# A change to a kernel

A Trainium2 kernel in raw Bass. Each change is traced through the code before it is run; then its result is given, and at the end why.

## The inputs

From the reference program:

~~~python
kernel_name = 'mk_xattn_ffn_d4_seqx_r8_e91ff7'
~~~

The reference program's inputs, by name, type and shape:

~~~text
x: float32 [128, 64, 128]
ctx_1024: float32 [128, 64, 128]
mask_Bx1xSxS2_if1: int32 [128, 1, 64, 64]
mask_Bx1x1xS2_bk0: bool [128, 1, 1, 64]
mask_Bx1xSxS2_ik1: int32 [128, 1, 64, 64]
mask_BxSxS2_ik1: int32 [128, 64, 64]
L0_xattn_W_q: float32 [128, 128]
L0_xattn_b_q: float32 [128]
L0_xattn_W_k: float32 [128, 128]
L0_xattn_b_k: float32 [128]
L0_xattn_W_v: float32 [128, 128]
L0_xattn_b_v: float32 [128]
L0_xattn_W_o: float32 [128, 128]
L0_xattn_b_o: float32 [128]
L0_ffn_gate_w: float32 [128, 8]
L0_ffn_gate_b: float32 [8]
L0_ffn_expert_w: float32 [8, 128, 128]
L0_ffn_expert_b: float32 [8, 128]
L1_xattn_Wq: float32 [128, 128]
L1_xattn_Wk: float32 [128, 128]
L1_xattn_Wv: float32 [128, 128]
L1_xattn_Wo: float32 [128, 128]
L1_xattn_rel_bias: float32 [16, 32]
L1_ffn_gate_w: float32 [2, 128]
L1_ffn_w1: float32 [2, 128, 512]
L1_ffn_b1: float32 [2, 512]
L1_ffn_w2: float32 [2, 512, 128]
L1_ffn_b2: float32 [2, 128]
L1_ffn_sw1: float32 [128, 512]
L1_ffn_sb1: float32 [512]
L1_ffn_sw2: float32 [512, 128]
L1_ffn_sb2: float32 [128]
L2_xattn_Wq: float32 [128, 128]
L2_xattn_bq: float32 [128]
L2_xattn_Wk: float32 [128, 128]
L2_xattn_bk: float32 [128]
L2_xattn_Wv: float32 [128, 128]
L2_xattn_bv: float32 [128]
L2_xattn_Wo: float32 [128, 128]
L2_xattn_bo: float32 [128]
L2_ffn_router_w: float32 [7, 128]
L2_ffn_routing_bias: float32 [7]
L2_ffn_sw1: float32 [352, 128]
L2_ffn_sw2: float32 [128, 352]
L2_ffn_sw3: float32 [352, 128]
L2_ffn_ew1: float32 [7, 352, 128]
L2_ffn_ew2: float32 [7, 128, 352]
L2_ffn_ew3: float32 [7, 352, 128]
L3_xattn_gamma: float32 [128]
L3_xattn_beta: float32 [128]
L3_ffn_Wq: float32 [4, 128, 128]
L3_ffn_bq: float32 [4, 128]
L3_ffn_Wk: float32 [4, 128, 128]
L3_ffn_bk: float32 [4, 128]
L3_ffn_Wv: float32 [4, 128, 128]
L3_ffn_bv: float32 [4, 128]
L3_ffn_Wg1: float32 [128, 128]
L3_ffn_bg1: float32 [128]
L3_ffn_Wg2: float32 [128, 4]
L3_ffn_bg2: float32 [4]
L3_ffn_Wo: float32 [128, 128]
L3_ffn_bo: float32 [128]
~~~

## The kernel

This version passes the check below. Parts that the changes do not touch are left out, as marked.

~~~python
from contextlib import ExitStack
import itertools
import math
import numpy as np
import concourse.bass as bass
from concourse import mybir
ALU = mybir.AluOpType
ACT = mybir.ActivationFunctionType
AX = mybir.AxisListType
F32 = mybir.dt.float32
F32R = mybir.dt.float32r
BF16 = mybir.dt.bfloat16
I32 = mybir.dt.int32
U8 = mybir.dt.uint8
P = 128
S = 64
B2 = 2
H = 16
DH = P // H
# ... lines 20 to 25 stand in the diff
        if last is not None:
            n = min(n, last)
        if n <= 0:
            return
    eng.wait_ge(sem, n)
def run_steps(eng, count, depth, ring, step):
    for i in range(count + depth):
# ... lines 33 to 43 left out
def allocate(c, nc, ctx, NT):
    c.nc, c.NT = nc, NT
    c.sb = lambda name, shape, dt=F32: ctx.enter_context(nc.sbuf_tensor(name, shape, dt))
# ... lines 47 to 51 left out
    c.ident = c.sb("ident", [P, P])
    c.ident_bf = c.sb("ident_bf", [P, P], BF16)
    c.head_of_row = c.sb("head_of_row", [P, 4])
    c.batch_of_row = c.sb("batch_of_row", [P, P], BF16)
def load_x(c, x_dram, parts, sems, rel=None, first=None):
    NT = c.NT
# ... lines 58 to 60 left out
    with ExitStack() as ctx:
# ... lines 62 to 90 left out
        def _(pool):
            run = chain(pool, made)
            run(pool.memset(c.ident[:, :], 0.0))
            run(pool.affine_select(out=c.ident[:, :], in_=c.ident[:, :], compare_op=ALU.not_equal, fill=1.0,
                                   base=0, pattern=[[-1, P]], channel_multiplier=1))
            run(pool.tensor_copy(c.ident_bf[:, :], c.ident[:, :]))
# ... lines 97 to 136 left out
def spread_relative(sp, rel, spread):
    for b in range(B2):
        sp.dma_start(rel["bias"][S * b:S * b + S, :, :],
                     bass.AP(rel["scratch"].tensor, 0, [[1, S], [2 * S, H], [1, S]])).then_inc(spread, 16)
def split_relative(pool, rel, spread, made):
    bias, high, parts = rel["bias"], rel["high"], rel["parts"]
    pool.wait_ge(spread, 16 * B2)
    pool.tensor_copy(parts[0:S, :, :], bias[0:S, :, :]).then_inc(made, 1)
    pool.tensor_copy(high[S:P, :, :], bias[S:P, :, :]).then_inc(made, 1)
    pool.wait_ge(made, 2)
    pool.tensor_tensor(parts[S:P, :, :], bias[S:P, :, :], high[S:P, :, :], ALU.subtract).then_inc(made, 1)
    pool.wait_ge(made, 3)
class Scales:
    def __init__(self, c, name, sems, den=None, times=None, tiles=None):
        self.tiles = slice(0, tiles or c.NT)
# ... lines 152 to 185 left out
    def scalar(self, act):
        c = self.c
        if self.times is not None:
            dst, src, factor = self.times
            act.activation(dst, src, ACT.Copy, scale=factor).then_inc(self.times_made, 1)
# ... lines 191 to 208 left out
def attention(c, name, sems, w, mask=None, key_mask=False, rel=None, scale=1.0, ctxT=None, q_bias=None, k_bias=None,
              v_bias_col=None, out_bias=None, moe=None, out=None, late=(), times=None, ready=None, gates=None,
              split=None):
    nc, NT = c.nc, c.NT
    DEPTH = 8
    masked = mask is not None
    with ExitStack() as ctx:
        sb = lambda n, shape, dt=F32: ctx.enter_context(nc.sbuf_tensor(f"{name}_{n}", shape, dt))
        pb = lambda n, shape: ctx.enter_context(nc.psum_tensor(f"{name}_{n}", shape, F32))
        sem = lambda n: sems(f"{name}_{n}")
        xhat = sb("xhat", [P, RING, P])
        xT = sb("xT", [P, RING, P])
# ... lines 221 to 224 left out
        ctx_sb = None if moe else sb("ctxT", [P, RING, P])
# ... lines 226 to 230 left out
        less = sb("less_max", [P, 2, H, S])
        PT = sb("probs_T", [P, 2, 8, P])
# ... lines 233 to 237 left out
            M_raw = sb("mask_raw", [P, RING, MC, S], U8 if key_mask else I32)
            Mb = sb("mask_bias", [P, RING, MC, S], BF16)
        psS = pb("S", [P, 4, 512])
# ... lines 241 to 243 left out
        psO = pb("O", [P, 512])
        ON, Y = 256, 256
        ctx_loaded = [] if moe else [sem(f"ctx_loaded{r}") for r in range(RING)]
        mask_loaded = [sem(f"mask_loaded{r}") for r in range(RING)] if masked else []
        xhat_made, xT_done, xT_kept = sem("xhat_made"), sem("xT_done"), sem("xT_kept")
        qk_done, qk_kept, v_done, v_kept = sem("qk_done"), sem("qk_kept"), sem("v_done"), sem("v_kept")
        wide_made, mask_made, s_done = sem("wide_made"), sem("mask_made"), sem("s_done")
        max_made, less_made = sem("max_made"), sem("less_made")
        pt0_done, pt1_done, pt0_kept, pt1_kept = sem("pt0_done"), sem("pt1_done"), sem("pt0_kept"), sem("pt1_kept")
        o_done, rden_made, on_made = sem("o_done"), sem("rden_made"), sem("on_made")
# ... lines 254 to 258 left out
        if split:
            W = split[0].shape[1]
# ... lines 261 to 279 left out
        def _(sp):
            def step(i, r):
# ... lines 282 to 290 left out
                for u, s in at(i, r, 0):
                    if not moe:
                        wait(sp, v_done, u - 3)
                        sp.dma_start(ctx_sb[:, s, :], ctxT[:, bass.ds(u * P, P)]).then_inc(ctx_loaded[s], 16)
                    if masked:
                        wait(sp, mask_made, u - 3)
                        for g in range(4):
                            if key_mask:
                                sp.dma_start(M_raw[32 * g:32 * g + B2, s, 0, :], mask[bass.ds(u * B2, B2), :]
                                             ).then_inc(mask_loaded[s], 16)
                            else:
                                sp.dma_start(M_raw[32 * g:32 * g + 32, s, :, :],
                                             mask[bass.ds(u * P, P), :].rearrange("(c i) k -> i c k", c=4)
                                             ).then_inc(mask_loaded[s], 16)
# ... lines 305 to 323 left out
        def _(pool):
# ... lines 325 to 331 left out
            def step(i, r):
                if masked:
                    for u, s in at(i, r, 2):
                        wait(pool, mask_loaded[s], turns(u, s, 64))
                        wait(pool, s_done, u - 3)
# ... lines 337 to 339 left out
                for u, s in at(i, r, 3):
                    wait(pool, qk_kept, u + 1)
                    wait(pool, s_done, u - 3)
# ... lines 343 to 368 left out
        def _(pe):
            def transposed(u, s, half):
                for gj in range(4):
                    h = 8 * half + 2 * gj
                    mm = pe.transpose(psPT[:, P * gj:P * gj + P],
                                      less[:, s % 2, h:h + 2, :].rearrange("p h k -> p (h k)"), c.ident[:, :])
                return mm
            def step(i, r):
# ... lines 377 to 379 left out
                for u, s in at(i, r, 4):
# ... lines 381 to 385 left out
                    for b in range(B2):
                        for h in range(2):
# ... lines 388 to 390 left out
                            mm = pe.matmul(o.rearrange("p (g d) -> p g d", d=DH), src[:, b * S:b * S + S],
                                           wv.rearrange("k (g h d) -> k g h d", g=8, h=2)[:, :, h, :],
                                           start=b == 0, stop=True, skip_group_check=True)
                    mm.then_inc(v_done, 1)
                for u, s in at(i, r, 4):
# ... lines 396 to 416 left out
                    for g in range(4):
                        for b in range(B2):
                            mm = pe.matmul(psS[S * b:S * b + S, g, 0:256],
# ... lines 420 to 422 left out
                    mm.then_inc(s_done, 1)
                for u, s in at(i, r, 1):
# ... lines 425 to 427 left out
                    pe.transpose(psTY[:, 0:P], xhat[:, s, :], c.ident[:, :]).then_inc(xT_done, 1)
                for u, s in at(i, r, 7):
                    wait(pe, on_made, u + 1)
                    pe.transpose(psO[:, ON:ON + P], On[:, s, :], c.ident[:, :]).then_inc(oT_done, 1)
# ... lines 432 to 435 left out
                for u, s in at(i, r, 2):
# ... lines 437 to 441 left out
                    if moe:
                        wait(pe, wc_made, u + 1)
                        for o in (0, P):
                            for b in range(B2):
                                mm = pe.matmul(psQKV[:, o + S * b:o + S * b + S], Wc[:, s, b, o:o + P],
                                               xT[:, s, S * b:S * b + S], start=o == 0 and b == 0, stop=True,
                                               skip_group_check=True)
                    else:
                        pe.matmul(psQKV[:, 0:P], w["q"][:, 0, :], xT[:, s, :], start=True, stop=True,
                                  skip_group_check=True)
                        mm = pe.matmul(psQKV[:, P:2 * P], w["k"][:, 0, :], ctx_sb[:, s, :], start=False, stop=True,
                                       skip_group_check=True)
                    mm.then_inc(qk_done, 1)
                for u, s in at(i, r, 6):
# ... lines 456 to 458 left out
                    for gj in range(8):
                        for q in (0, 2, 1, 3):
                            rows = slice(32 * q, 32 * q + 32)
                            mm = pe.matmul(psO[rows, 18 * gj:18 * gj + 18], PT[:, s % 2, gj, rows],
# ... lines 463 to 465 left out
                    mm.then_inc(o_done, 1)
                for u, s in at(i, r, 7):
# ... lines 468 to 470 left out
                    pe.matmul(psTY[:, Y:Y + P], oT[:, s, :], w["o"][:, :], start=True, stop=True,
                              skip_group_check=True).then_inc(y_done, 1)
# ... lines 473 to 477 left out
        def _(act):
            if scales:
                scales.scalar(act)
            def step(i, r):
# ... lines 482 to 486 left out
                for u, s in at(i, r, 4):
# ... lines 488 to 490 left out
                    wait(act, o_done, u - 3)
# ... lines 492 to 501 left out
                for u, s in at(i, r, 7):
# ... lines 503 to 512 left out
                    else:
                        act.activation(oT[:, s, :], psO[:, ON:ON + P], ACT.Copy).then_inc(oT_kept, 1)
                if not moe:
                    for u, s in at(i, r, 1):
                        wait(act, xT_done, u + 1)
                        wait(act, qk_done, u - 3)
                        act.activation(xT[:, s, :], psTY[:, 0:P], ACT.Copy).then_inc(xT_kept, 1)
                for u, s in at(i, r, 5):
                    wait(act, o_done, u - 1)
# ... lines 522 to 524 left out
                for u, s in at(i, r, 2):
                    wait(act, qk_done, u + 1)
                    wait(act, s_done, u - 3)
                    wait(act, wide_made, u - 3)
                    qd, kd = still, flat
                    if moe:
                        for b in range(B2):
                            cols = slice(S * b, S * b + S)
                            act.activation(qd[:, s, cols], psQKV[:, cols], ACT.Identity, scale=scale,
                                           bias=moe["q_bias"][:, bass.ds(B2 * u + b, 1)])
                            last = act.activation(kd[:, s, cols], psQKV[:, P + S * b:P + S * b + S], ACT.Identity,
                                                  bias=moe["k_bias"][:, bass.ds(B2 * u + b, 1)])
                        last.then_inc(qk_kept, 1)
                    elif q_bias is not None:
                        scales.ready(act, u, True)
                        act.activation(qd[:, s, :], psQKV[:, 0:P], ACT.Identity, scale=scale, bias=q_bias)
                        act.activation(kd[:, s, :], psQKV[:, P:2 * P], ACT.Identity, bias=k_bias).then_inc(qk_kept, 1)
                    else:
                        act.activation(qd[:, s, :], psQKV[:, 0:P], ACT.Copy)
                        act.activation(kd[:, s, :], psQKV[:, P:2 * P], ACT.Copy).then_inc(qk_kept, 1)
# ... lines 545 to 645 left out
def linear_attention(c, name, sems, w, mask, scale, ctxT, q_bias, k_bias, v_bias, out_bias, times):
    nc, NT = c.nc, c.NT
    DEPTH = 8
    FILL = 1e-9
    with ExitStack() as ctx:
        sb = lambda n, shape, dt=F32: ctx.enter_context(nc.sbuf_tensor(f"{name}_{n}", shape, dt))
        pb = lambda n, shape: ctx.enter_context(nc.psum_tensor(f"{name}_{n}", shape, F32))
        sem = lambda n: sems(f"{name}_{n}")
        xhat, xT = sb("xhat", [P, RING, P]), sb("xT", [P, RING, P])
        ctx_sb = sb("ctxT", [P, RING, P])
# ... lines 656 to 658 left out
        M_raw = sb("mask_raw", [P, RING, S], I32)
        W = sb("weights", [P, RING, H, S])
        X, mark = sb("X", [P, 2, P]), sb("mark", [P, 1])
        psS, psX = pb("S", [P, 4, 512]), pb("psX", [P, B2, 512])
        psTQK, psVY = pb("TQK", [P, 512]), pb("VY", [P, 512])
        Q, K, Y = P, 2 * P, P
        ctx_loaded = [sem(f"ctx_loaded{r}") for r in range(RING)]
        mask_loaded = [sem(f"mask_loaded{r}") for r in range(RING)]
        cleared, xhat_made, xT_done, xT_kept = sem("cleared"), sem("xhat_made"), sem("xT_done"), sem("xT_kept")
        v_done, v_kept, qk_done, qk_kept = sem("v_done"), sem("v_kept"), sem("qk_done"), sem("qk_kept")
        wide_made, s_done = sem("wide_made"), sem("s_done")
# ... lines 670 to 707 left out
        def _(pe):
            def step(i, r):
# ... lines 710 to 714 left out
                for u, s in at(i, r, 4):
                    wait(pe, wide_made, u + 1)
                    for g in range(4):
                        for b in range(B2):
                            mm = pe.matmul(psS[S * b:S * b + S, g, 0:256],
# ... lines 720 to 732 left out
                for u, s in at(i, r, 2):
                    wait(pe, v_kept, u)
                    wait(pe, ctx_loaded[s], turns(u, s))
                    pe.matmul(psVY[:, 0:P], ctx_sb[:, s, :], w["v"][:, 0, :], start=True, stop=True,
                              skip_group_check=True).then_inc(v_done, 1)
                for u, s in at(i, r, 6):
# ... lines 739 to 741 left out
                    pe.matmul(psVY[:, Y:Y + P], X[:, s % 2, :], w["o"][:, :], start=True, stop=True,
                              skip_group_check=True).then_inc(y_done, 1)
                for u, s in at(i, r, 2):
                    wait(pe, xT_kept, u + 2, NT)
                    pe.matmul(psTQK[:, K:K + P], w["k"][:, 0, :], ctx_sb[:, s, :], start=True, stop=True,
                              skip_group_check=True)
                    pe.matmul(psTQK[:, Q:Q + P], w["q"][:, 0, :], xT[:, s, :], start=False, stop=True,
                              skip_group_check=True).then_inc(qk_done, 1)
                for u, s in at(i, r, 5):
                    if u >= NT - 3:
                        wait(pe, v_kept, u + 1)
                    for j in range(4):
                        for g in range(4):
                            for b in range(B2):
                                mm = pe.matmul(psX[32 * g:32 * g + 32, b, 0:S],
# ... lines 757 to 853 left out
class Front:
    def __init__(self, c, name, ctx, sems, extra=0):
        nc = c.nc
        self.c = c
        self.xhat = ctx.enter_context(nc.sbuf_tensor(name + "_xhat", [P, 2, GT, P + extra], F32))
        self.xh = ctx.enter_context(nc.sbuf_tensor(name + "_xh", [P, 2, N4], F32R))
        self.xl = ctx.enter_context(nc.sbuf_tensor(name + "_xl", [P, 2, N4], F32R))
        self.psT = ctx.enter_context(nc.psum_tensor(name + "_psT", [P, N4], F32))
# ... lines 862 to 902 left out
        mm = pe.matmul(psR[WIDE * j:WIDE * j + WIDE, 0:P], wide[:, :], xT[:, P * j:P * j + P], start=True, stop=True,
                       skip_group_check=True, tile_position=(0, WIDE * j))
    return mm
def gate_logits(c, name, sems, gate, bias, E, r):
    nc, NT, NG = c.nc, c.NT, c.NT // GT
    with ExitStack() as ctx:
        xT = ctx.enter_context(nc.sbuf_tensor(name + "_xT", [P, 2, N4], F32))
# ... lines 910 to 993 left out
def chosen_gates(c, name, sems, k, gate, bias, expert_w, expert_b, rel, E=8, THRESHOLD=0.1):
    nc, NT, NG = c.nc, c.NT, c.NT // GT
    CT = P // E
    CG, NC = CT // GT, NT // CT
    STEPS = NG + 8
    with ExitStack() as ctx:
        sb = lambda n, shape, dt=F32: ctx.enter_context(nc.sbuf_tensor(f"{name}_{n}", shape, dt))
        sem = lambda n: sems(f"{name}_{n}")
        staged = sb("staged", [P, E, P])
        xhat, xT, red = sb("xhat", [P, 2, GT, P]), sb("xT", [P, 2, N4]), sb("red", [P, 2, CT])
        psT = ctx.enter_context(nc.psum_tensor(name + "_psT", [P, 2, N4], F32))
        psL = ctx.enter_context(nc.psum_tensor(name + "_psL", [P, NC, N4], F32))
        psR = ctx.enter_context(nc.psum_tensor(name + "_psR", [P, N4], F32))
        wide, rowsT = sb("gate_wide", [P, WIDE]), sb("rows_T", [P, 2, P])
        widened, r_done, r_kept = sem("widened"), sem("r_done"), sem("r_kept")
        psW = ctx.enter_context(nc.psum_tensor(name + "_psW", [P, N4], F32))
# ... lines 1010 to 1087 left out
        def _(dve):
            scales.vector(dve)
            run = chain(dve, gates)
            for i in range(STEPS):
# ... lines 1092 to 1108 left out
                for q in chunk(i, CG + 3):
                    L, R = logits(q), red[:, q % 2, :]
# ... lines 1111 to 1118 left out
                for q in chunk(i, CG + 5):
                    L, R = logits(q), red[:, q % 2, :]
# ... lines 1121 to 1124 left out
                for q in chunk(i, CG + 6):
                    L, R = logits(q), red[:, q % 2, :]
# ... lines 1127 to 1134 left out
def soft_moe(c, name, sems, k, later, E=8, HALF=4):
    nc, NT = c.nc, c.NT
    NP, CT = NT // 2, P // E
    with ExitStack() as ctx:
        sem = lambda n: sems(f"{name}_{n}")
        psA = ctx.enter_context(nc.psum_tensor(name + "_psA", [P, 2, HALF, P], F32))
        psD = ctx.enter_context(nc.psum_tensor(name + "_psD", [P, 4, HALF, P], F32))
        psB = ctx.enter_context(nc.psum_tensor(name + "_psB", [P, 2, GT, P], F32))
        parts = ctx.enter_context(nc.sbuf_tensor(name + "_parts", [P, 4, HALF, P], F32))
# ... lines 1144 to 1229 left out
def routed_relu(c, name, sems, gd, w1, b1, w2, out_bias, sorted_x=None, HC=4):
    nc, NT, NG = c.nc, c.NT, c.NT // GT
    UNITS = 3 * HC
    with ExitStack() as ctx:
        f = Front(c, name, ctx, sems)
        sb = lambda n, shape, dt=F32: ctx.enter_context(nc.sbuf_tensor(f"{name}_{n}", shape, dt))
        pb = lambda n, shape: ctx.enter_context(nc.psum_tensor(f"{name}_{n}", shape, F32))
        sem = lambda n: sems(f"{name}_{n}")
# ... lines 1238 to 1241 left out
        psD, psH, psY, psO = pb("D", [P, N4]), pb("H", [P, 2, N4]), pb("Y", [P, 2, N4]), pb("O", [P, N4])
# ... lines 1243 to 1245 left out
        used, y_done, y_kept, o_done = sem("used"), sem("y_done"), sem("y_kept"), sem("o_done")
# ... lines 1247 to 1251 left out
        at = steps_of(NG)
# ... lines 1253 to 1260 left out
        def _(pe):
            def second(u, s, q):
# ... lines 1263 to 1265 left out
                mm = products(pe, psY[:, s, :], w2[0][:, q, :], w2[1][:, q, :], hh[:, q % 3, :], hl[:, q % 3, :],
                              first=q == 0, last=q == UNITS - 1)
                mm.then_inc(used, 1)
            def step(i, r):
                for q in range(UNITS):
# ... lines 1271 to 1283 left out
                    for u, s in at(i, r, 2):
                        if q < 3:
                            second(u, s, q + UNITS - 3)
                        if q == 4:
                            wait(pe, y_kept, u + 1)
                            wait(pe, summed, u * GT)
                            for k in range(GT):
                                mm = pe.transpose(psO[:, P * k:P * k + P], ysb[:, s, P * k:P * k + P],
                                                  c.ident[:, :])
                            mm.then_inc(o_done, 1)
# ... lines 1294 to 1302 left out
        def _(act):
            def step(i, r):
                for q in range(UNITS):
# ... lines 1306 to 1312 left out
                    for u, s in at(i, r, 2):
                        if q == 2:
                            wait(act, used, u * UNITS + UNITS)
                            wait(act, o_done, u - 1)
                            act.activation(ysb[:, s, :], psY[:, s, :], ACT.Identity, bias=out_bias).then_inc(y_kept, 1)
                    for u, s in at(i, r, 0):
                        if q == 0:
                            wait(act, f.xT_done, u - 1)
                        for k in ((0,), (1, 2), (), (3,))[q] if q < 4 else ():
                            t = u * GT + k
                            last = act.activation(f.xhat[:, s, k, :], c.x[:, t, :], ACT.Identity,
                                                  bias=c.nmr[:, bass.ds(t, 1)], scale=c.rstd[:, bass.ds(t, 1)])
# ... lines 1325 to 1352 left out
        def _(dve):
            def step(i, r):
                for q in range(UNITS):
# ... lines 1356 to 1364 left out
                    for u, s in at(i, r, 2):
                        if q == 7:
                            wait(dve, o_done, u + 1)
# ... lines 1368 to 1395 left out
def clear_sorted(sp, sorted_x, zero, spare, cleared, PARTS=4):
# ... lines 1397 to 1403 left out
def route_tokens(c, name, sems, r, E):
    nc, NT = c.nc, c.NT
    NR = r.groups
    MOST = -(-NT * P // N4)
    with ExitStack() as ctx:
        sb = lambda n, shape, dt=F32: ctx.enter_context(nc.sbuf_tensor(f"{name}_{n}", shape, dt))
        sem = lambda n: sems(f"{name}_{n}")
# ... lines 1411 to 1414 left out
        before, one = sb("before", [P, P], BF16), sb("one", [P, P], BF16)
# ... lines 1416 to 1419 left out
        psW = ctx.enter_context(nc.psum_tensor(name + "_psW", [P, NT * E], F32))
# ... lines 1421 to 1425 left out
        L = c.logits[:, :, 0:E]
# ... lines 1427 to 1458 left out
        def _(dve):
# ... lines 1460 to 1470 left out
            dve.tensor_copy(r.own[:, :], psI[:, 0:1]).then_inc(own_kept, 1)
# ... lines 1472 to 1506 left out
def swiglu(c, name, sems, r, IP, E):
    nc, NT = c.nc, c.NT
# ... lines 1509 to 1512 left out
    with ExitStack() as ctx:
        f = Front(c, name, ctx, sems, 1)
        sb = lambda n, shape, dt=F32: ctx.enter_context(nc.sbuf_tensor(f"{name}_{n}", shape, dt))
        pb = lambda n, shape: ctx.enter_context(nc.psum_tensor(f"{name}_{n}", shape, F32))
        sem = lambda n: sems(f"{name}_{n}")
# ... lines 1518 to 1522 left out
        psA, psG, psY, psO = pb("A", [P, 2, N4]), pb("G", [P, 2, N4]), pb("Y", [P, 2, N4]), pb("O", [P, N4])
        a_done, a_kept, h_made = sem("a_done"), sem("a_kept"), sem("h_made")
        hh_made, hl_made, used = sem("hh_made"), sem("hl_made"), sem("used")
        y_kept, o_done, o_kept = sem("y_kept"), sem("o_done"), sem("o_kept")
# ... lines 1527 to 1532 left out
        at = steps_of(NG)
# ... lines 1534 to 1567 left out
        def _(pool):
# ... lines 1569 to 1576 left out
            def step(i, r_):
                for q in range(IC):
# ... lines 1579 to 1588 left out
                    if q == 1:
                        for g, u, s in own_at(i, r_, 2):
# ... lines 1591 to 1593 left out
                            pool.tensor_copy(token[:, g % TR, :], f.xhat[:, s, :, P].bitcast(I32)
# ... lines 1595 to 1607 left out
        def _(pe):
            def step(i, r_):
                for q in range(IC):
                    for u, s in at(i, r_, 2):
# ... lines 1612 to 1619 left out
                        for ps, o in ((psA, 0), (psG, IP)):
                            cols = slice(o + q * P, o + q * P + P)
                            mm = products(pe, ps[:, z, :], wu_h[:, cols], wu_l[:, cols], f.xh[:, s, :], f.xl[:, s, :])
                        mm.then_inc(a_done, 1)
                    for u, s in at(i, r_, 3):
# ... lines 1625 to 1628 left out
                        cols = slice(2 * IP + q * P, 2 * IP + q * P + P)
                        products(pe, psY[:, s, :], wu_h[:, cols], wu_l[:, cols], hh[:, q, :], hl[:, q, :],
                                 first=q == 0, last=q == IC - 1).then_inc(used, 1)
                    if q == 1:
                        for u, s in at(i, r_, 1):
# ... lines 1634 to 1636 left out
                            for k in range(GT):
                                src = f.xhat[:, s, k, 0:P] if routed(u) else r.xhat[:, u * GT + k, 0:P]
                                mm = pe.transpose(f.psT[:, P * k:P * k + P], src, c.ident[:, :])
                            mm.then_inc(f.xT_done, 1)
                        for u, s in at(i, r_, 4):
                            wait(pe, y_kept, u + 1)
                            wait(pe, o_kept, u)
                            for k in range(GT):
                                mm = pe.transpose(psO[:, P * k:P * k + P], yT[:, s, P * k:P * k + P], c.ident[:, :])
                            mm.then_inc(o_done, 1)
            run_all(pe, step)
        @block.scalar
        def _(act):
            def step(i, r_):
                for q in range(IC):
# ... lines 1652 to 1656 left out
                    for u, s, p in before(i, r_, q):
# ... lines 1658 to 1660 left out
                        act.activation(hh[:, p, :], h[:, p, :], ACT.Copy).then_inc(hh_made, 1)
                    if q == 0:
                        for u, s in at(i, r_, 4):
                            wait(act, used, u * IC + IC)
                            wait(act, o_done, u - 1)
                            act.activation(yT[:, s, :], psY[:, s, :], ACT.Copy).then_inc(y_kept, 1)
# ... lines 1667 to 1672 left out
        def _(dve):
            def step(i, r_):
# ... lines 1675 to 1689 left out
                for g, u, s in own_at(i, r_, 4):
                    wait(dve, o_done, u + 1)
                    wait(dve, y_stored[s], (g - s) * 8 * GT)
                    dve.tensor_copy(y_out[:, s].rearrange("p t d -> p (t d)"), psO[:, :]).then_inc(o_kept, 1)
                for u, s in shared_at(i, r_, 4):
                    wait(dve, o_done, u + 1)
                    for k in range(GT):
                        t = u * GT + k
                        last = dve.scalar_tensor_tensor(out=c.x[:, t, :], in0=psO[:, P * k:P * k + P],
# ... lines 1699 to 1704 left out
class RootScales:
# ... lines 1706 to 1738 left out
    def seed(self, dve, n):
        self.behind(dve, n, 3)
        dve.tensor_scalar(self.root.bitcast(I32), self.var.bitcast(I32), -0.5, float(0x5F3759DF), ALU.mult, ALU.add
# ... lines 1742 to 1758 left out
def gather_attention(c, name, sems, r, ctx_dram, ctxT, mask, gamma, beta, scale):
    nc, NT = c.nc, c.NT
    GR, GO = 8, 16
    LAST = 20
    with ExitStack() as octx:
        o_all = octx.enter_context(nc.sbuf_tensor(name + "_o_all", [P, NT, P + 1], F32))
        with ExitStack() as ctx:
            sb = lambda n, shape, dt=F32: ctx.enter_context(nc.sbuf_tensor(f"{name}_{n}", shape, dt))
# ... lines 1767 to 1776 stand in the diff
            new_tmp = sb("new_tmp", [P, 5, GO])
            psX, psS, psP, psO = (pb("X", [P, 2, 512]), pb("S", [P, 2, 512]), pb("P", [P, 2, 512]),
# ... lines 1779 to 1785 stand in the diff
            mb_made, s_done, max_made = sem("mb_made"), sem("s_done"), sem("max_made")
            p_made, pT_done, pT_kept, o_done = sem("p_made"), sem("pT_done"), sem("pT_kept"), sem("o_done")
            o_kept, o_stats, o_scales = sem("o_kept"), sem("o_stats"), sem("o_scales")
            x_based, o_normed, o_normed_dve, o_scaled = (sem("x_based"), sem("o_normed"), sem("o_normed_dve"),
                                                         sem("o_scaled"))
            x_new, x_new_stats, new_scales = sem("x_new"), sem("x_new_stats"), sem("new_scales")
            groups = lambda v, size: lambda u: v[:, u:u + size]
            of_x = RootScales(name + "_x", sems, lambda u: xs, tmp, groups(c.rstd, GR), groups(c.nmr, GR), scales_made,
# ... lines 1794 to 1802 left out
            def group_at(i, lag, size=GR):
# ... lines 1804 to 1808 left out
            def turns(u):
                return (u // RING + 1) * 16
            @block.sync
            def _(sp):
                for i in range(-2 * GR, NT + LAST):
                    for u, n in group_at(i, -2 * GR):
                        sp.dma_start(r.xhat[:, u:u + GR, 0:P],
# ... lines 1816 to 1822 stand in the diff
                        wait(sp, s_done, u - 3)
# ... lines 1824 to 1834 stand in the diff
                        x4 = c.x[:, u:u + GT, :]
                        pool.tensor_tensor(x4, x4, beta.unsqueeze(1).broadcast_to([P, GT, P]), ALU.add
                                           ).then_inc(x_based, 1)
                    for u, n in four_at(i, 43):
                        pool.wait_ge(o_normed, (n + 1) * (GT - 1))
                        pool.wait_ge(o_normed_dve, n + 1)
                        x4, o4 = c.x[:, u:u + GT, :], o_all[:, u:u + GT, 0:P]
                        pool.tensor_tensor(o4, o4, gamma.unsqueeze(1).broadcast_to([P, GT, P]), ALU.mult
                                           ).then_inc(o_scaled, 1)
                        pool.wait_ge(o_scaled, n + 1)
                        pool.wait_ge(x_based, n + 1)
                        pool.tensor_tensor(x4, x4, o4, ALU.add).then_inc(x_new, 1)
# ... lines 1847 to 1880 stand in the diff
                        pe.transpose(psX[:, u % 2, 0:P], xhat[:, s, :], c.ident[:, :]).then_inc(xT_done, 1)
            @block.scalar
            def _(act):
                for i in range(NT + 40):
# ... lines 1885 to 1891 stand in the diff
                        wait(act, s_done, u - 3)
                        act.activation(xT[:, s, :], psX[:, u % 2, 0:P], ACT.Copy).then_inc(xT_kept, 1)
# ... lines 1894 to 1900 stand in the diff
                    for u, s in at(i, 11):
                        wait(act, scales_made, u // GR + 1)
                        wait(act, xT_done, u - 3)
                        act.activation(xhat[:, s, :], c.x[:, u, :], ACT.Identity, bias=c.nmr[:, u:u + 1],
                                       scale=c.rstd[:, u:u + 1]).then_inc(xhat_made, 1)
                    for u, s in at(i, 39):
                        if u % GT == GT - 1:
                            continue
                        wait(act, o_scales, u // GO + 1)
                        act.activation(o_all[:, u, 0:P], o_all[:, u, 0:P], ACT.Identity, bias=o_nmr[:, u:u + 1],
                                       scale=o_rstd[:, u:u + 1]).then_inc(o_normed, 1)
            @block.vector
            def _(dve):
                for i in range(NT + 47):
                    for u, n in group_at(i, 8):
                        wait(dve, x_stats, u + GR)
# ... lines 1917 to 1923 left out
                    for which, lag, size in ((of_x, 9, GR), (of_o, 37, GO), (of_new, 61, GO)):
                        for u, n in group_at(i, lag, size):
                            which.squared(dve, n, 0)
                    for which, lag, size in ((of_x, 10, GR), (of_o, 38, GO), (of_new, 62, GO)):
                        for u, n in group_at(i, lag, size):
                            which.refined(dve, u, n, 1)
                    for u, s in at(i, 0):
                        if u % GR == 0:
                            dve.wait_ge(y_loaded[u // GR], 16)
# ... lines 1933 to 1935 left out
                    for which, lag, size in ((of_x, 8, GR), (of_o, 36, GO), (of_new, 60, GO)):
                        for u, n in group_at(i, lag, size):
                            which.between(dve, n)
                    for which, lag, size in ((of_x, 9, GR), (of_o, 37, GO), (of_new, 61, GO)):
                        for u, n in group_at(i, lag, size):
                            which.scaled(dve, n, 0)
                    for which, lag, size in ((of_x, 10, GR), (of_o, 38, GO), (of_new, 62, GO)):
# ... lines 1943 to 1947 left out
                    for which, lag, size in ((of_x, 8, GR), (of_o, 36, GO), (of_new, 60, GO)):
                        for u, n in group_at(i, lag, size):
                            which.total(dve, n)
                    for which, lag, size in ((of_x, 9, GR), (of_o, 37, GO), (of_new, 61, GO)):
                        for u, n in group_at(i, lag, size):
                            which.refined(dve, u, n, 0)
                    for which, lag, size in ((of_x, 10, GR), (of_o, 38, GO), (of_new, 62, GO)):
                        for u, n in group_at(i, lag, size):
                            which.scaled(dve, n, 2)
                    for u, s in at(i, 0):
                        wait(dve, x_summed, u + 1)
                        dve.bn_stats(xs[:, u % GR, :], c.x[:, u, :]).then_inc(x_stats, 1)
                    for which, lag, size in ((of_x, 8, GR), (of_o, 36, GO), (of_new, 60, GO)):
                        for u, n in group_at(i, lag, size):
                            which.variance(dve, n)
                    for which, lag, size in ((of_x, 9, GR), (of_o, 37, GO), (of_new, 61, GO)):
                        for u, n in group_at(i, lag, size):
                            which.squared(dve, n, 1)
                    for which, lag, size in ((of_x, 10, GR), (of_o, 38, GO), (of_new, 62, GO)):
                        for u, n in group_at(i, lag, size):
                            which.refined(dve, u, n, 2)
# ... lines 1969 to 1975 stand in the diff
                            which.seed(dve, n)
                    for which, lag, size in ((of_x, 9, GR), (of_o, 37, GO), (of_new, 61, GO)):
                        for u, n in group_at(i, lag, size):
                            which.scaled(dve, n, 1)
                    for which, lag, size in ((of_x, 10, GR), (of_o, 38, GO), (of_new, 62, GO)):
                        for u, n in group_at(i, lag, size):
# ... lines 1982 to 1989 stand in the diff
                        wait(dve, o_scales, u // GO + 1)
                        dve.tensor_scalar(o_all[:, u, 0:P], o_all[:, u, 0:P], o_rstd[:, u:u + 1], o_nmr[:, u:u + 1],
                                          ALU.mult, ALU.add).then_inc(o_normed_dve, 1)
                    for u, s in at(i, 44):
                        wait(dve, x_new, u // GT + 1)
                        dve.bn_stats(c.stats[:, u, :], c.x[:, u, :]).then_inc(x_new_stats, 1)
                dve.wait_ge(new_scales, NT // GO)
def gate_constants(pool, moe, made, E):
# ... lines 1998 to 2000 left out
    for b in range(B2):
        for half in range(B2):
            run(pool.memset(moe["mean_of"][S * half:S * half + S, b:b + 1], 1.0 / S if half == b else 0.0))
# ... lines 2004 to 2007 left out
def mixture_gates(c, name, sems, wg1, bg1, wg2, bg2, bias_w, moe, scale, E=4, TOP_K=2):
    nc, NT = c.nc, c.NT
    NB = B2 * NT
    with ExitStack() as ctx:
        sb = lambda n, shape, dt=F32: ctx.enter_context(nc.sbuf_tensor(f"{name}_{n}", shape, dt))
        pb = lambda n, shape: ctx.enter_context(nc.psum_tensor(f"{name}_{n}", shape, F32))
        sem = lambda n: sems(f"{name}_{n}")
        mean_of, every, mean_rstd, earlier, place = (moe[n] for n in ("mean_of", "every", "mean_rstd", "earlier",
                                                                       "place"))
# ... lines 2017 to 2021 left out
        at, last, first = sb("at", [NB, E]), sb("last", [NB, 1]), sb("first", [NB, 1])
        two, part = sb("two", [NB, 2]), sb("part", [NB, E])
        psP, psH, psL, psW, psB = (pb("P", [P, 512]), pb("Hd", [P, 512]), pb("L", [P, 512]), pb("W", [P, 512]),
# ... lines 2025 to 2034 left out
        def _(dve):
# ... lines 2036 to 2045 left out
            run(dve.tensor_reduce(red[:, :], lg[:, :], AX.X, ALU.max))
# ... lines 2047 to 2049 left out
            run(dve.tensor_tensor(tie[:, :, :], other, mine, ALU.is_equal))
            run(dve.tensor_tensor(tie[:, :, :], tie[:, :, :], earlier[:, :, :], ALU.mult))
            run(dve.tensor_tensor(pair[:, :, :], pair[:, :, :], tie[:, :, :], ALU.add))
            run(dve.tensor_reduce(rank[:, :], pair[:, :, :], AX.X, ALU.add))
# ... lines 2054 to 2056 left out
            run(dve.tensor_reduce(last[:, :], at[:, :], AX.X, ALU.max))
            run(dve.tensor_reduce(first[:, :], at[:, :], AX.X, ALU.add))
# ... lines 2059 to 2062 left out
            run(dve.tensor_reduce(red[:, :], w[:, :], AX.X, ALU.add))
# ... lines 2064 to 2066 left out
            for j, where in enumerate((first, last)):
                run(dve.scalar_tensor_tensor(out=part[:, :], in0=place[:, :], scalar=where[:, 0:1], in1=w[:, :],
                                             op0=ALU.is_equal, op1=ALU.mult))
                run(dve.tensor_reduce(two[:, j:j + 1], part[:, :], AX.X, ALU.add))
            dve.tensor_copy(two[:, :], two[:, :]).then_inc(two_made, 1)
            dve.wait_ge(at_spread, 1)
            run(dve.tensor_copy(moe["at"][:, :, :].rearrange("p j b -> p (j b)"), psA[:, 0:2 * NB]))
            dve.wait_ge(two_spread, 1)
            run(dve.tensor_copy(moe["two"][:, :, :].rearrange("p j b -> p (j b)"), psP[:, 0:2 * NB]))
# ... lines 2076 to 2082 left out
        def _(pe):
            pe.wait_ge(spread_made, 1)
            pe.matmul(psP[:, 0:P], mean_nmr[:, :, :, :].rearrange("p q k b -> p (q k b)"), every[:, :], start=True,
                      stop=False, skip_group_check=True)
            pe.wait_ge(spread_made, 2)
            for t in range(NT):
                q = t % 4
                mm = pe.matmul(psP[32 * q:32 * q + 32, 0:P], mean_rstd[:, 32 * t:32 * t + 32], c.x[:, t, :],
                               start=False, stop=t >= NT - 4, skip_group_check=True, tile_position=(0, 32 * q))
            mm.then_inc(pooled_done, 1)
            pe.wait_ge(rows_kept, 1)
            pe.transpose(psW[:, 0:P], rows[:, :], c.ident[:, :]).then_inc(turned, 1)
# ... lines 2095 to 2099 left out
            for j, where in enumerate((first, last)):
                mm = pe.matmul(psA[:, j * NB:(j + 1) * NB], where[:, 0:1].broadcast_to([NB, P]), c.ident[0:NB, 0:NB],
                               start=True, stop=True, skip_group_check=True)
            mm.then_inc(at_spread, 1)
            pe.wait_ge(two_made, 1)
            for j in range(2):
                mm = pe.matmul(psP[:, j * NB:(j + 1) * NB], two[:, j:j + 1].broadcast_to([NB, P]),
                               c.ident[0:NB, 0:NB], start=True, stop=True, skip_group_check=True)
            mm.then_inc(two_spread, 1)
            pe.wait_ge(w_made, 1)
            pe.transpose(psW[0:E, 0:NB], w[:, :], c.ident[0:NB, 0:NB]).then_inc(pe_done, 1)
            pe.wait_ge(wT_made, 1)
            for j in range(3):
                mm = pe.matmul(psB[:, j * P:j * P + NB], bias_w[:, j, :], wT[:, :], start=j == 0, stop=True,
                               skip_group_check=True)
            mm.then_inc(pe_done, 1)
        @block.scalar
        def _(act):
            act.wait_ge(pooled_done, 1)
            act.activation(rows[:, :], psP[:, 0:P], ACT.Copy).then_inc(rows_kept, 1)
            act.wait_ge(turned, 1)
            act.activation(pooled[:, :].rearrange("p (k q b) -> p q k b", q=4, b=B2),
                           psW[:, 0:P].rearrange("p (q k b) -> p q k b", q=4, b=B2), ACT.Copy).then_inc(act_done, 1)
            act.wait_ge(pe_done, 1)
            act.activation(hidden[:, :], psH[:, 0:NB], ACT.Relu, bias=bg1).then_inc(act_done, 1)
            act.wait_ge(exp_in, 1)
            act.activation(lg[:, :], lg[:, :], ACT.Exp).then_inc(act_done, 1)
def store_x(c, out, sems):
    NT = c.NT
# ... lines 2129 to 2142 left out
def program(nc, a, out, NT, stages):
    with ExitStack() as outer:
# ... lines 2145 to 2159 left out
            def sb(n, shape, dt=F32):
                return ctx.enter_context(nc.sbuf_tensor(f"{name}_w_{n}", shape, dt))
# ... lines 2162 to 2174 left out
            def sb(n, shape, dt=F32):
                return c.sb(f"{name}_w_{n}", shape, dt)
# ... lines 2177 to 2195 left out
                   "bias": sb("rel_bias", [P, H, S]), "high": sb("rel_high", [P, H, S], F32R),
# ... lines 2197 to 2249 left out
            moe = {"two": sb("two", [P, 2, B2 * NT]), "at": sb("at", [P, 2, B2 * NT], I32),
                   "q_bias": sb("q_bias", [P, P]), "k_bias": sb("k_bias", [P, P]),
                   "v_bias": sb("v_bias", [P, P]),
                   "mean_of": sb("mean_of", [P, B2]), "every": sb("every", [P, P]),
                   "mean_rstd": sb("mean_rstd", [P, NT // 4 * (P + B2)]),
                   "earlier": sb("earlier", [B2 * NT, E, E]), "place": sb("place", [B2 * NT, E])}
# ... lines 2256 to 2259 left out
        if "L0a" in stages:
            w, bq, bk, bv, bo, bqs = L0a_set
            attention(c, "L0a", sems, w, mask=a["mask0"], scale=SC, ctxT=a["ctx_T"],
# ... lines 2263 to 2278 left out
        if "L1a" in stages:
# ... lines 2280 to 2291 left out
            attention(c, "L1a", sems, w, mask=a["mask1"], key_mask=True, rel=rel, ctxT=a["ctx_T"],
# ... lines 2293 to 2388 left out
    I = inp["L2_ffn_sw1"].shape[0]
# ... lines 2390 to 2410 left out
~~~

## The check

Each version is built for the chip and then run in the instruction-level simulator with its race detector on. The run must end, and the outputs must be finite and agree with the reference within bounds. A version can fail by a data race, a semaphore race, a deadlock, NaN or inf, wrong values, a read of memory that it has not written, or a refusal by the build. The simulator fills memory that was never written with NaN and refuses most reads of bytes that still belong to an earlier tile.

## Change 1, to the kernel above

~~~diff
--- before.py
+++ after.py
@@ -20,6 +20,7 @@
 RING = 4
 EPS = 1e-5
 MASKED = -(2.0 ** 100)
+APART = -(2.0 ** 120)
 IN_RANGE = "at most four places of 384 columns, added up from products of 0 or 1 with 0, 384, 768 and 1152"
 def wait(eng, sem, n, last=None):
     if isinstance(n, int):
@@ -1767,10 +1768,10 @@
             pb = lambda n, shape: ctx.enter_context(nc.psum_tensor(f"{name}_{n}", shape, F32))
             sem = lambda n: sems(f"{name}_{n}")
             xhat, xT = sb("xhat", [P, RING, P]), sb("xT", [P, RING, P])
-            kT, v = sb("ctxT", [P, RING, P]), sb("ctx", [S, RING, B2, P + 1])
-            m_raw, mb = sb("mask_raw", [P, GR, S], I32), sb("mask_bias", [P, NT, S], BF16)
+            kT, v = sb("ctxT", [P, RING, P]), sb("ctx", [P, RING, P + 1])
+            m_raw, mb = sb("mask_raw", [P, GR, S], I32), sb("mask_bias", [P, 2, GR, P], BF16)
             less = sb("less_max", [P, RING])
-            pr, prT = sb("probs", [P, RING, S]), sb("probs_T", [S, RING, P])
+            pr, prT = sb("probs", [P, RING, P]), sb("probs_T", [P, RING, P])
             xs, tmp = sb("x_stats", [P, GR, 6]), sb("x_tmp", [P, 5, GR])
             os, o_tmp = sb("o_stats", [P, GO, 6]), sb("o_tmp", [P, 5, GO])
             o_rstd, o_nmr = sb("o_rstd", [P, NT]), sb("o_nmr", [P, NT])
@@ -1779,7 +1780,7 @@
                                   pb("O", [P, 2, 512]))
             k_loaded = [sem(f"ctxT_loaded{q}") for q in range(RING)]
             v_loaded = [sem(f"ctx_loaded{q}") for q in range(RING)]
-            m_loaded, ones_made = sem("mask_loaded"), sem("ones_made")
+            m_loaded, ones_made, apart_made = sem("mask_loaded"), sem("ones_made"), sem("apart_made")
             y_loaded = [sem(f"y_loaded{q}") for q in range(NT // GR)]
             x_summed, x_stats, scales_made = sem("x_summed"), sem("x_stats"), sem("scales_made")
             xhat_made, xT_done, xT_kept = sem("xhat_made"), sem("xT_done"), sem("xT_kept")
@@ -1816,7 +1817,7 @@
                                      r.token_y[u * P:(u + GR) * P, :].rearrange("(t p) d -> p t d", p=P)
                                      ).then_inc(y_loaded[n], 16)
                     for u, n in group_at(i, 2):
-                        wait(sp, mb_made, n)
+                        wait(sp, mb_made, 2 * n)
                         sp.dma_start(m_raw[:, :, :], mask[u * P:(u + GR) * P, :].rearrange("(t p) k -> p t k", p=P)
                                      ).then_inc(m_loaded, 16)
                     for u, s in at(i, 8):
@@ -1824,11 +1825,12 @@
                         sp.dma_start(kT[:, s, :], ctxT[:, u * P:(u + 1) * P]).then_inc(k_loaded[s], 16)
                     for u, s in at(i, 12):
                         wait(sp, o_done, u - 3)
-                        sp.dma_start(v[:, s, :, 0:P], ctx_dram[u * P:(u + 1) * P, :].rearrange("(b t) d -> t b d", b=B2)
-                                     ).then_inc(v_loaded[s], 16)
+                        sp.dma_start(v[:, s, 0:P], ctx_dram[u * P:(u + 1) * P, :]).then_inc(v_loaded[s], 16)
             @block.gpsimd
             def _(pool):
-                pool.memset(v[:, :, :, P:P + 1], 1.0).then_inc(ones_made, 1)
+                for b in range(B2):
+                    pool.memset(mb[S * b:S * b + S, :, :, S * (1 - b):S * (1 - b) + S], APART).then_inc(apart_made, 1)
+                pool.memset(v[:, :, P:P + 1], 1.0).then_inc(ones_made, 1)
                 for i in range(NT + 44):
                     for u, n in four_at(i, 16):
                         pool.wait_ge(xhat_made, u + GT)
@@ -1847,34 +1849,27 @@
             @block.tensor
             def _(pe):
                 pe.wait_ge(ones_made, 1)
+                pe.wait_ge(apart_made, B2)
                 for i in range(NT + LAST):
                     for u, s in at(i, 16):
                         wait(pe, p_made, u + 1)
                         wait(pe, pT_kept, u - 1)
-                        pe.transpose(psP[0:S, u % 2, 0:P], pr[:, s, :], c.ident[:, :]).then_inc(pT_done, 1)
+                        pe.transpose(psP[:, u % 2, 0:P], pr[:, s, :], c.ident[:, :]).then_inc(pT_done, 1)
                     for u, s in at(i, 14):
-                        wait(pe, mb_made, u // GR + 1)
+                        wait(pe, mb_made, 2 * (u // GR + 1))
                         wait(pe, p_made, u - 1)
                         wait(pe, k_loaded[s], turns(u))
                         wait(pe, xT_kept, u + 1)
-                        for b in range(B2):
-                            half = slice(S * b, S * b + S)
-                            pe.matmul(psS[half, u % 2, 0:S], c.ident_bf[:, half], mb[:, u, :],
-                                      start=True, stop=False, skip_group_check=True)
-                        for b in range(B2):
-                            half = slice(S * b, S * b + S)
-                            mm = pe.matmul(psS[half, u % 2, 0:S], xT[:, s, half], kT[:, s, half],
-                                           start=False, stop=True, skip_group_check=True)
-                        mm.then_inc(s_done, 1)
+                        pe.matmul(psS[:, u % 2, 0:P], c.ident_bf[:, :], mb[:, u // GR % 2, u % GR, :],
+                                  start=True, stop=False, skip_group_check=True)
+                        pe.matmul(psS[:, u % 2, 0:P], xT[:, s, :], kT[:, s, :],
+                                  start=False, stop=True, skip_group_check=True).then_inc(s_done, 1)
                     for u, s in at(i, 18):
                         wait(pe, pT_kept, u + 1)
                         wait(pe, v_loaded[s], turns(u))
                         wait(pe, o_kept, u - 1)
-                        for b in range(B2):
-                            half = slice(S * b, S * b + S)
-                            mm = pe.matmul(psO[half, u % 2, 0:P + 1], prT[:, s, half], v[:, s, b, :],
-                                           start=True, stop=True, skip_group_check=True)
-                        mm.then_inc(o_done, 1)
+                        pe.matmul(psO[:, u % 2, 0:P + 1], prT[:, s, :], v[:, s, :],
+                                  start=True, stop=True, skip_group_check=True).then_inc(o_done, 1)
                     for u, s in at(i, 12):
                         wait(pe, xhat_made, u + 1)
                         wait(pe, xT_kept, u - 1)
@@ -1885,7 +1880,7 @@
                     for u, s in at(i, 15):
                         wait(act, max_made, u + 1)
                         wait(act, pT_done, u - 3)
-                        act.activation(pr[:, s, :], psS[:, u % 2, 0:S], ACT.Exp, bias=less[:, s:s + 1]
+                        act.activation(pr[:, s, :], psS[:, u % 2, 0:P], ACT.Exp, bias=less[:, s:s + 1]
                                        ).then_inc(p_made, 1)
                     for u, s in at(i, 13):
                         wait(act, xT_done, u + 1)
@@ -1894,7 +1889,7 @@
                     for u, s in at(i, 17):
                         wait(act, pT_done, u + 1)
                         wait(act, o_done, u - 3)
-                        act.activation(prT[:, s, :], psP[0:S, u % 2, 0:P], ACT.Copy).then_inc(pT_kept, 1)
+                        act.activation(prT[:, s, :], psP[:, u % 2, 0:P], ACT.Copy).then_inc(pT_kept, 1)
                     for u, s in at(i, 19):
                         wait(act, o_done, u + 1)
                         act.activation(o_all[:, u, :], psO[:, u % 2, 0:P + 1], ACT.Copy).then_inc(o_kept, 1)
@@ -1969,7 +1964,7 @@
                     for u, s in at(i, 14):
                         wait(dve, s_done, u + 1)
                         wait(dve, p_made, u - 3)
-                        dve.tensor_reduce(less[:, s:s + 1], psS[:, u % 2, 0:S], AX.X, ALU.max, negate=True
+                        dve.tensor_reduce(less[:, s:s + 1], psS[:, u % 2, 0:P], AX.X, ALU.max, negate=True
                                           ).then_inc(max_made, 1)
                     for which, lag, size in ((of_x, 8, GR), (of_o, 36, GO), (of_new, 60, GO)):
                         for u, n in group_at(i, lag, size):
@@ -1982,8 +1977,11 @@
                             which.shift(dve, u, n)
                     for u, n in group_at(i, 11):
                         wait(dve, m_loaded, 16 * (n + 1))
-                        dve.tensor_scalar(mb[:, u:u + GR, :], m_raw[:, :, :], 0.0, MASKED, ALU.is_equal, ALU.mult
-                                          ).then_inc(mb_made, 1)
+                        wait(dve, s_done, u - GR)
+                        for b in range(B2):
+                            own = slice(S * b, S * b + S)
+                            dve.tensor_scalar(mb[own, n % 2, :, own], m_raw[own, :, :], 0.0, MASKED, ALU.is_equal,
+                                              ALU.mult).then_inc(mb_made, 1)
                     for u, s in at(i, 39):
                         if u % GT < GT - 1:
                             continue
~~~

### Trace

1. The diff, hunk by hunk.
- H1: constant `APART = -(2.0 ** 120)`.
- H2: `v` goes from [S, RING, B2, P+1] to [P, RING, P+1]; `mb` from [P, NT, S] to [P, 2, GR, P] BF16; `pr` and `prT` become [P, RING, P].
- H3: new semaphore `apart_made`.
- H4: SP waits `mb_made >= 2 * n` before reloading `m_raw`.
- H5: the `v` load is one plain [128, 128] DMA; Pool gains two memsets of `mb` blocks; the ones column is re-indexed.
- H6: PE waits `apart_made >= 2` and `mb_made >= 2 * (u // GR + 1)`; the transpose fills `psP[:, u % 2, 0:P]`; scores are two 128-wide matmuls into `psS`; one matmul goes into `psO`.
- H7, H8: ACT Exp over `0:P`; ACT copy of `psP` over all partitions.
- H9: DVE max over `0:P`.
- H10: DVE writes `mb[own, n % 2, :, own]` twice per group behind `wait(dve, s_done, u - GR)`.

2. Who writes `mb` before its first read? The memset with b=0 covers partitions 0:64, columns 64:128; b=1 covers partitions 64:128, columns 0:64; both span both slots and all GR rows. DVE writes partitions 0:64, columns 0:64 and partitions 64:128, columns 64:128 of slot `n % 2`. The four blocks tile [128, 128]. PE reads `mb[:, u // GR % 2, u % GR, :]` after `pe.wait_ge(apart_made, B2)` and after `mb_made >= 2 * (u // GR + 1)`. For u=0 that is slot 0 with `mb_made >= 2`; for u=8, slot 1 with `mb_made >= 4`. No unwritten byte is read.

3. Do Pool's memsets race DVE's writes? For group 0 no semaphore joins them. The elements are disjoint: on partitions 0:64 each row holds 128 bf16, DVE owns bytes 0 to 127 and Pool bytes 128 to 255. The address ranges interleave, but no byte is shared. The two memsets sit on different partitions, and the `v` memset after them touches another tensor. `apart_made` is awaited only at its full count, 2.

4. `mb_made` counts. Each group adds 2, one per `tensor_scalar`. SP reloads `m_raw` for group n after `mb_made >= 2n`: n=0 returns at once, n=1 needs 2, meaning both halves of group 0 have read `m_raw`. Could group 1's increments fill that count? They need `m_loaded >= 32`, which needs this very load. Could PE's wait for 2(n+1) be met early? The increments of group n+1 follow on the DVE queue, which the Trainium skill, "PSUM — Partial Sum Buffer", calls strict FIFO, with engine-attached increments firing on completion. `m_loaded` has one DMA in flight at a time, since each load follows the previous group's reads.

5. Slot reuse of `mb`. Group n overwrites slot `n % 2`, last read by tiles of group n−2, the last of which is tile u − GR − 1. Its scores bring `s_done` to u − GR. For n=0 the count is −8 and for n=1 it is 0, both skipped; for n=2, u=16, the wait is `s_done >= 8`, tiles 0 to 7, exactly slot 0's readers. For n=3, u=24, it is 16, tiles 8 to 15 in slot 1. The increment sits on the second matmul, while the first is the reader; the same skill page states that matmuls start and complete in program order, so the wait covers it.

6. Can the new wait deadlock? The bodies of `at` and `group_at` are left out; the lags are read as printed. DVE at i = u + 11 needs `s_done >= u − 8`. Earlier in its own stream, at i = u + 10, the reduce for tile u − 4 already waited `s_done >= u − 3`. The new wait is implied and never blocks. SP at i = u + 2 needs DVE's group n−1 step at i = u + 3 of the DVE stream, which depends on tiles up to u − 11, whose loads SP issued at earlier steps (kT for tile u − 11 at i = u − 3). The ordering is the former one with doubled counts, and no cycle forms.

7. `psS` accumulation. The first matmul has `start=True` and writes 128 partitions, 128 columns of bank `u % 2`; the second accumulates on the same elements. Banks: psX, psS, psP and psO take two each, 8 in total, unchanged. Readers of tile u−2 in the same bank: ACT, covered by `wait(pe, p_made, u - 1)`, and DVE, which precedes ACT through `max_made`. For one tile, DVE and ACT never overlap on its bank, since ACT waits `max_made >= u + 1`.

8. Values. −2^120 is a power of two inside the bf16 exponent range, so it is exact. The identity matmul adds zeros times finite values and yields `mb`. Cross-batch scores of ordinary size vanish in −2^120 without overflow. Row maximum: an unmasked row takes its own-batch maximum. A fully masked row has own entries at −2^100, above −2^120, so the maximum is −2^100 as before; cross entries give exp of about −1.3e36, which is 0. No infinity arises: the sum −2^120 + 2^100 is finite in fp32. The Trainium skill, "ScalarE activation tables: per-element evaluation and per-set limits", sends large negative inputs to a saturation cubic; the input here is finite and of the same kind as the masked −2^100 entries.

9. `pr`, `psP`, `prT`. `pr[:, s, :]` is [128 queries, 128 keys]; the transpose gives [128 keys, 128 queries] in `psP[:, u % 2, 0:P]`, with the [128, 128] identity. Guards remain: `pT_kept >= u − 1` for the bank, `pT_done >= u − 3` for `pr`, `o_done >= u − 3` for `prT`. All shapes match between producer and consumer.

10. `v` layout. The old load put DRAM row b·64 + t at `v[t, s, b]`; the new one puts it on partition b·64 + t. `kT` column b·64 + t is the same key, as the old `kT[:, s, half]` shows. The product `prT.T @ v` sums 128 keys, of which the other batch's 64 carry weight 0, so output and denominator (column P, ones on all 128 partitions) equal the former ones. Width 129 fits one bank. The DMA writes columns 0:128, the memset column 128; `v_loaded[s]` still gains 16 per load, matching `turns(u)`.

11. Legality and space. DVE operands start at partitions 0 and 64, input and output alike, with one SBUF input. Pool memsets target SBUF at partitions 0 and 64, 64 partitions each, as in `gate_constants`. The removed loops carried no waits. Per partition, `v` drops from 4128 to 2064 bytes, `pr` grows by 1024, `mb` is 4096 against 128·NT. With at least two groups, NT ≥ 16, growth is at most 1008 bytes; the total cannot be formed.

12. Weighing. No fault follows from the printed lines. The riskiest new access is DVE's overwrite of `mb[own, n % 2, :, own]`, closed by `wait(dve, s_done, u - GR)` with an exact count; next is the unordered but byte-disjoint Pool memset beside it, closed for the reader by `pe.wait_ge(apart_made, B2)`. The forecast is a pass.

Verdict before the run: it passes the check (chance of passing: 85 in 100).

### Result

The version failed with a data race.

~~~text
RaceCondition: Serialization hazard (Pool instruction with Q7 core 0 writing SBUF partitions 64-79 then Pool instruction with Q7 core 4 writing SBUF partitions 64-79): the earlier instruction is Pool instruction #1112 and engine Pool is only synchronized with Pool instructions through #1110 when the current instruction issues; two Q7 cores both reading, or both writing, the same 16 SBUF partitions at the same time can corrupt data and hang the Pool engine (seen on trn2 hardware). Make the Pool engine wait for the earlier instruction's completion before it issues the current one.
Earlier instruction:
I-37143 :  PL Memset out=[dt.bfloat16@L3a_mask_bias_set+131072:[[2048, 64], [128, 16], [1, 64]]] mode=Const constant=64384  update:S[L3a_apart_made]++1
Current instruction:
I-37144 :  PL Memset out=[dt.float32@L3a_ctx_set+128:[[516, 128], [129, 4]]] mode=Const constant=1065353216  update:S[L3a_ones_made]++1
~~~

## Trying a fix

The message names two Pool memsets with no completion wait between them. The earlier is the b=1 memset of `mb`: offset 131072 over a row of 2048 is partition 64, so its Q7 core 0 writes partitions 64-79. The current one is the `v` ones memset: it covers 128 partitions from 0, so core 4 writes 64-79. Core 4 may start it while core 0 is still busy; separate tensors do not help. The added `pool.memset(mb[S * b:S * b + S, ...` loop set this off. The b=0 and b=1 memsets touch different partitions. Pool must see the b=1 completion before the `v` memset. Moving `v` first would only reverse the same pair, so a wait on `apart_made` at its full count, `B2`, goes between them. `split_relative` and `gate_constants` use half ranges too, but with waits or `run`.

~~~diff
--- before.py
+++ after.py
@@ -1831,4 +1831,5 @@
                 for b in range(B2):
                     pool.memset(mb[S * b:S * b + S, :, :, S * (1 - b):S * (1 - b) + S], APART).then_inc(apart_made, 1)
+                pool.wait_ge(apart_made, B2)
                 pool.memset(v[:, :, P:P + 1], 1.0).then_inc(ones_made, 1)
                 for i in range(NT + 44):
~~~

Both `mb` memsets complete before the `v` memset issues, and the later printed Pool work spans all 128 partitions from 0, so cores and partitions agree again. The two increments come from instructions ahead of the wait, so it cannot deadlock, and no count or allocation changes. What remains is a second fault hidden by the early stop, such as the interleaved DVE and Pool writes of `mb`. The bytes are disjoint, so a pass is likely. Chance of passing: 88 in 100.

The patched version passed the check.

The run confirms the added wait clears the reported hazard and that no second fault shows in the simulator; the patched version was not run on a chip. The wait cures the fault by a real completion order and keeps the whole change. It gives up only the overlap of the `v` memset with the `mb` memsets. The printed code shows no other place to mend; that `run` in `gate_constants` waits is likely, since `chain` is left out.

## Why change 1 failed

The deciding rule comes from the message: two Q7 cores must not both read, or both write, the same 16 partitions at once, whatever the tensors. The Trainium skill, "GPSIMD Engine Reference", agrees that consecutive Pool instructions are no barrier between cores.

Before the change, the `v` memset came first in the block and no `mb` memset stood beside it. `v` then had 64 partitions, starting at 0. For the chip, the message reports corruption and hangs seen on trn2 (not run here).

The trace in hindsight. Step 3 visited the exact pair and closed it wrongly: "The two memsets sit on different partitions, and the `v` memset after them touches another tensor." It assumed that disjoint bytes make neighbouring Pool instructions safe, and asked neither which Q7 core serves which partitions nor what orders them.

The printed code showed no Pool wait between the memsets. It also showed Pool waits elsewhere: `split_relative` puts `pool.wait_ge(made, 2)` after its copy on `S:P`, before a subtraction that reads that copy's result, and `gate_constants` wraps its memsets in `run(...)`, whose body is left out. Step 11 cited `gate_constants` for legality and overlooked that wrapper.

The counts in steps 2, 4, 5 and 11 recount correctly. Step 4 uses its citation for DVE only; the page it names does call the GpSimd queue strict FIFO too, which does not order the Q7 cores against each other. Step 12's "No fault follows from the printed lines" is false. Its judgement that the DVE overwrite and the byte-disjoint DVE and Pool writes of `mb` are closed agrees with the patched version's pass.

To carry over. The Q7 cores are counted from an operand's start partition. When two GpSimd compute instructions, adjacent or not, both read or both write overlapping partition ranges that start at different partitions, check that Pool waits for the first one's completion before it issues the second, even where they touch different tensors.
